# Reordering of the Scalar and Vector engine work inside each pipeline slot: held fills, reciprocal copy, context normalisation and row minimum

A Trainium2 kernel in raw Bass, reviewed for correctness before it was run.

## The reference

~~~python
import numpy as np
import jax
import jax.numpy as jnp
def _softmax(x, axis=-1):
    return jax.nn.softmax(x, axis=axis)
def _gelu(x):
    return jax.nn.gelu(x, approximate=True)
def _silu(x):
    return jax.nn.silu(x)
def _sigmoid(x):
    return jax.nn.sigmoid(x)
def _layernorm(x, axis=-1, eps=1e-05):
    m = jnp.mean(x, axis=axis, keepdims=True)
    v = jnp.var(x, axis=axis, keepdims=True)
    return (x - m) / jnp.sqrt(v + eps)
def _scatter_add(tgt, idx, src, axis=0):
    return tgt.at[idx].add(src)
def _segment_sum(src, seg, n):
    return jax.ops.segment_sum(src, seg, n)
kernel_name = 'mk_xattn_ffn_d1_seqx_r2_6088c4'
def setup_inputs(seed: int=0):
    np.random.seed(seed)
    _w = jnp.asarray
    def _rec_inputs():
        import jax
        import jax.numpy as jnp
        _rk = jax.random.key(seed)
        x = -0.0002928 + 1 * jax.random.normal(jax.random.fold_in(_rk, 1), (2, 2048, 512), jnp.float32)
        _lenS = 2048 - jax.random.randint(jax.random.fold_in(_rk, 7), (2,), 0, max(1, 2048 // 4) + 1, jnp.int32)
        _lenS2 = 128 - jax.random.randint(jax.random.fold_in(_rk, 8), (2,), 0, max(1, 128 // 4) + 1, jnp.int32)
        _ctx_1024P = jax.random.normal(jax.random.fold_in(_rk, 11), (2, 16, 512), jnp.float32)
        _ctx_1024c = jax.random.dirichlet(jax.random.fold_in(_rk, 511), 0.3 * jnp.ones((16,), jnp.float32), (2, 128))
        _ctx_1024t = jnp.einsum('bsk,bkd->bsd', _ctx_1024c, _ctx_1024P)
        _ctx_1024t = _ctx_1024t * jax.lax.rsqrt(jnp.mean(jnp.square(_ctx_1024t)) + 1e-12) * 0.953939
        ctx_1024 = -1.39393e-06 + 0.999914 * (_ctx_1024t + 0.3 * jax.random.normal(jax.random.fold_in(_rk, 611), (2, 128, 512), jnp.float32))
        _validS = jnp.arange(2048)[None, :] < _lenS[:, None]
        _validS2 = jnp.arange(128)[None, :] < _lenS2[:, None]
        _causal = jnp.tril(jnp.ones((2048, 2048), dtype=bool))
        mask_Bx1xSxS2_fk0 = jnp.where(jnp.broadcast_to(_validS2[:, None, None, :], (2, 1, 2048, 128)), 0.0, 1.0).astype(jnp.float32)
        return (x, ctx_1024, mask_Bx1xSxS2_fk0)
    x, ctx_1024, mask_Bx1xSxS2_fk0 = _rec_inputs()
    def _L0_xattn_setup():
        import jax, jax.numpy as jnp
        import numpy as np
        MODEL_SIZE = 512
        H = 16
        KEY_SIZE = MODEL_SIZE // H
        key = jax.random.key(seed)
        ks = jax.random.split(key, 12)
        B, Q, K, D = (2, 1024, 1024, MODEL_SIZE)
        s = 1.0 / np.sqrt(D)
        inp = {'decoder_output': jax.random.normal(ks[0], (B, Q, D), jnp.float32), 'encoder_output': jax.random.normal(ks[1], (B, K, D), jnp.float32), 'mask': jax.random.randint(ks[2], (B, 1, Q, K), 0, 2).astype(jnp.float32), 'wq_w': jax.random.normal(ks[3], (D, D), jnp.float32) * s, 'wq_b': jnp.zeros((D,), jnp.float32), 'wk_w': jax.random.normal(ks[4], (D, D), jnp.float32) * s, 'wk_b': jnp.zeros((D,), jnp.float32), 'wv_w': jax.random.normal(ks[5], (D, D), jnp.float32) * s, 'wv_b': jnp.zeros((D,), jnp.float32), 'wo_w': jax.random.normal(ks[6], (D, D), jnp.float32) * s, 'wo_b': jnp.zeros((D,), jnp.float32)}
        return inp
    _L0_xattn_all = _L0_xattn_setup()
    _L0_xattn_in = {k: v for k, v in _L0_xattn_all.items() if k in ('wq_w', 'wq_b', 'wk_w', 'wk_b', 'wv_w', 'wv_b', 'wo_w', 'wo_b')}
    del _L0_xattn_all
    def _L0_ffn_setup():
        import jax, jax.numpy as jnp
        import numpy as np
        B, N, D = (4, 1024, 512)
        SPARSITY = 0.01
        key = jax.random.key(seed)
        k1, k2, k3 = jax.random.split(key, 3)
        x = jax.random.normal(k1, (B, N, D), dtype=jnp.float32)
        spatial = jax.random.normal(k2, (D, D), dtype=jnp.float32) * 0.02
        freq = jnp.fft.fft(spatial, axis=-1)
        k = int(D * SPARSITY)
        mag = jnp.abs(freq)
        kth = jax.lax.top_k(mag, k)[0][:, -1:]
        w_sparse = jnp.where(mag >= kth, freq, 0.0 + 0j)
        bias = jax.random.normal(k3, (D,), dtype=jnp.float32) * 0.01
        return {'x': x, 'w_freq_real': jnp.real(w_sparse).astype(jnp.float32), 'w_freq_imag': jnp.imag(w_sparse).astype(jnp.float32), 'bias': bias}
    _L0_ffn_all = _L0_ffn_setup()
    _L0_ffn_in = {k: v for k, v in _L0_ffn_all.items() if k in ('w_freq_real', 'w_freq_imag', 'bias')}
    del _L0_ffn_all
    return {'x': x, 'ctx_1024': ctx_1024, 'mask_Bx1xSxS2_fk0': mask_Bx1xSxS2_fk0, 'L0_xattn_wq_w': _L0_xattn_in['wq_w'], 'L0_xattn_wq_b': _L0_xattn_in['wq_b'], 'L0_xattn_wk_w': _L0_xattn_in['wk_w'], 'L0_xattn_wk_b': _L0_xattn_in['wk_b'], 'L0_xattn_wv_w': _L0_xattn_in['wv_w'], 'L0_xattn_wv_b': _L0_xattn_in['wv_b'], 'L0_xattn_wo_w': _L0_xattn_in['wo_w'], 'L0_xattn_wo_b': _L0_xattn_in['wo_b'], 'L0_ffn_w_freq_real': _L0_ffn_in['w_freq_real'], 'L0_ffn_w_freq_imag': _L0_ffn_in['w_freq_imag'], 'L0_ffn_bias': _L0_ffn_in['bias']}
def reference(x, ctx_1024, mask_Bx1xSxS2_fk0, L0_xattn_wq_w, L0_xattn_wq_b, L0_xattn_wk_w, L0_xattn_wk_b, L0_xattn_wv_w, L0_xattn_wv_b, L0_xattn_wo_w, L0_xattn_wo_b, L0_ffn_w_freq_real, L0_ffn_w_freq_imag, L0_ffn_bias):
    import jax
    import jax.numpy as jnp
    def _L0_xattn_ref(decoder_output, encoder_output, mask, wq_w, wq_b, wk_w, wk_b, wv_w, wv_b, wo_w, wo_b):
        import jax, jax.numpy as jnp
        import numpy as np
        MODEL_SIZE = 512
        H = 16
        KEY_SIZE = MODEL_SIZE // H
        B, Qs, D = decoder_output.shape
        Ks = encoder_output.shape[1]
        q = decoder_output @ wq_w + wq_b
        k = encoder_output @ wk_w + wk_b
        v = encoder_output @ wv_w + wv_b
        q = q.reshape(B, Qs, H, KEY_SIZE).transpose(0, 2, 1, 3)
        k = k.reshape(B, Ks, H, KEY_SIZE).transpose(0, 2, 1, 3)
        v = v.reshape(B, Ks, H, KEY_SIZE).transpose(0, 2, 1, 3)
        score = jnp.einsum('bhqd,bhkd->bhqk', q, k) / jnp.sqrt(jnp.asarray(KEY_SIZE, (score_dtype := q.dtype)))
        score = score * mask
        score = jnp.where(score == 0, jnp.asarray(-1000000000.0, score_dtype), score)
        alignment = jax.nn.softmax(score, axis=-1)
        context = jnp.einsum('bhqk,bhkd->bhqd', alignment, v)
        context = context.transpose(0, 2, 1, 3).reshape(B, Qs, D)
        return context @ wo_w + wo_b
    def _L0_ffn_ref(x, w_freq_real, w_freq_imag, bias):
        import jax, jax.numpy as jnp
        import numpy as np
        B, N, D = (4, 1024, 512)
        SPARSITY = 0.01
        w = jax.lax.complex(w_freq_real, w_freq_imag)
        x_freq = jnp.fft.fft(x, axis=-1)
        y_freq = jnp.einsum('bnd,do->bno', x_freq, w)
        y = jnp.real(jnp.fft.ifft(y_freq, axis=-1))
        return y + bias
    x = x + _L0_xattn_ref(_layernorm(x, axis=-1), ctx_1024, mask_Bx1xSxS2_fk0, L0_xattn_wq_w, L0_xattn_wq_b, L0_xattn_wk_w, L0_xattn_wk_b, L0_xattn_wv_w, L0_xattn_wv_b, L0_xattn_wo_w, L0_xattn_wo_b)
    x = x + _L0_ffn_ref(_layernorm(x, axis=-1), L0_ffn_w_freq_real, L0_ffn_w_freq_imag, L0_ffn_bias)
    return x
_drawn_inputs = setup_inputs
def setup_inputs(seed=0):
    import zlib
    import numpy as np
    out = dict(_drawn_inputs(seed))
    spreads = {'L0_xattn_wq_b': (0.0, 0.439),
     'L0_xattn_wk_b': (0.0, 0.8),
     'L0_xattn_wv_b': (0.0, 0.1),
     'L0_xattn_wo_b': (0.0, 0.1)}
    factors = {'L0_ffn_bias': 8.0}
    for name, (base, spread) in spreads.items():
        noise = np.random.default_rng([zlib.crc32(name.encode()), seed]).standard_normal(out[name].shape)
        drawn = base * np.exp(spread * noise) if base else spread * noise
        out[name] = jnp.asarray(drawn.astype(out[name].dtype))
    for name, factor in factors.items():
        out[name] = (out[name] * factor).astype(out[name].dtype)
    return out
~~~

## The kernel before

This version passed the check below.

Parts that the change does not touch are left out, as marked.

~~~python
from contextlib import ExitStack
import concourse.bass as bass
from concourse import mybir
ALU = mybir.AluOpType
ACT = mybir.ActivationFunctionType
AX = mybir.AxisListType
F32 = mybir.dt.float32
F32R = mybir.dt.float32r
F16 = mybir.dt.float16
D = 512
NB = 2
S = 2048
KEYS = 128
CH = 256
NC = NB * S // CH
NS = 4 * NC
V0, V1 = 2, NS + 16
NEG = 1e9
MASK_SCALE = 1e-9 / 32.0 ** 0.5 / 8.0
EPS = 1e-5
NX = 7
NM = 4
NT = 2
NZ = 3
NO = 8
SQ = 8.0
SO = 16.0
def plan():
    fills, slots, held, turned = [], {}, [], {}
    lead = [("W1", 0), ("CT", 0), ("CT", 1), ("K", 0), ("ST", 0), ("Q", 0, 0), ("Q", 0, 1), ("S", 0),
            ("W1", 1), ("Q", 0, 2), ("S", 1), ("K", 1), ("Q", 0, 3), ("ST", 1), ("Q", 1, 0), ("S", 2),
# ... lines 32 to 45 left out
    for v in range(V0, V1):
# ... lines 47 to 55 left out
        for f in queries.get(v, [divmod(v + 9, 4)]):
            if f[1] == 2 and 3 <= f[0] + 1 < NC:
                late.append(("ST", f[0] + 1))
            if f[0] < NC:
                late.append(("Q",) + f)
        if 0 <= v - 3 < NS and not late:
            late.append(("R", v - 3))
        base = len(fills)
        fills += mid + late
        mids = list(range(base, base + len(mid)))
        lates = list(range(base + len(mid), len(fills)))
        if 0 <= v - 3 < NS:
            turned[v - 3] = len(fills) - 1
        items = []
        if v % 2 == 0 and 0 <= v - 4 < NS:
            items += [("PV", v - 4), ("PV", v - 3)]
        if 0 <= v - 2 < NS:
            items += [("PT", v - 2, 0), ("PT", v - 2, 1)]
        items += [("G", n) for n in mids]
        if 0 <= v + 1 < NS:
            items += [("S", v + 1, 0), ("S", v + 1, 1)]
        items += [("G", n) for n in lates]
        slots[v] = (items, held, mids)
        held = lates
    return fills, front, slots, turned
def stats_slot(c, t):
# ... lines 82 to 90 left out
def build(nc, x, xt, ctx_in, mask, wq, bq, wk, bk, wv, bv, wo, bo, lparts, tables, bf, eye, sums, pick, out):
    fills, front, slots, turned = plan()
    at = {f: n for n, f in enumerate(fills)}
    with ExitStack() as stack:
        def sem(name):
            return stack.enter_context(nc.semaphore(name))
        base = 16512
        top = nc.sbuf_usable_end
        stack.enter_context(nc.sbuf_tensor("arena", [128, (top - base) // 4 - 16], F32))
# ... lines 100 to 184 left out
        bank = [stack.enter_context(nc.psum_tensor(f"bank{i}", [128, 512], F32)) for i in range(8)]
        A, PB, CX, G = bank[0:2], bank[2:4], bank[4], bank[5:8]
# ... lines 187 to 439 left out
            def scores(s, t):
                n = 2 * s + t
                c, g = divmod(s, 4)
                if n >= 2:
                    pe.wait_ge(tt_done, n - 1)
                if c == 0:
                    pe.wait_ge(kb_hi, 4 * (g // 2 + 1))
                    pe.wait_ge(kb_lo, 4 * (g // 2 + 1))
                    pe.wait_ge(g_free, at["Q", 0, g] + 1)
                    tok = slice(128 * t, 128 * t + 128)
                    for j in range(4):
                        last = full_mm(A[n % 2][:, 128 * j:128 * j + 128],
                                       [(qh[:, 0, g, tok], kbd[:, 0, g, j, :]), (ql[:, 0, g, tok], kbd[:, 0, g, j, :]),
                                        (qh[:, 0, g, tok], kbd[:, 1, g, j, :])])
                    last.then_inc(sc_done, 1)
                    return
                if s == 4:
                    pe.wait_ge(d_ks, 12 * 16)
                if g == 0:
                    pe.wait_ge(d_q[c % 2], 12 * 16 * ((c + 1) // 2))
                for j in range(4):
                    last = pe.matmul(A[n % 2][:, 128 * j:128 * j + 128], qs[c % 2][0:96, g, j, 128 * t:128 * t + 128],
                                     ks[0:96, g, j, c // (NC // NB), :], start=True, stop=True)
                last.then_inc(sc_done, 1)
            def turn(s, f):
                n = 2 * s + f
                pe.wait_ge(ex_done, s + 1)
                if n >= 2:
                    pe.wait_ge(pt_copied, n - 1)
                for i in range(2):
                    for t in range(2):
                        a = 256 * i + 128 * t
                        last = pe.transpose(PB[f][:, a:a + 128], zs[:, s % NZ, t, 2 * f + i, :], ident[:])
                last.then_inc(pt_done, 1)
            def weigh(s):
                c, g = divmod(s, 4)
                b = c // (NC // NB)
                pe.wait_ge(pt_copied, 2 * s + 2)
                if s >= 2:
                    pe.wait_ge(cn_done, s - s % 2)
                else:
                    pe.wait_ge(g_free, at["V", 0] + 1)
                o = slice(256 * (s % 2), 256 * (s % 2) + 256)
                for j in range(4):
                    h = 32 * (4 * g + j)
                    last = pe.matmul(CX[32 * j:32 * j + 32, o], vs[:, b, h:h + 32],
                                     pt[:, s % 2, j, :], start=True, stop=True)
                last.then_inc(pv_done, 1)
            def zeros(count):
                for i in range(count):
                    pe.matmul(CX[:, 0:256], qh[:, 1, 0, 0:128], qh[:, 1, 1, :], start=True, stop=True)
            pe.wait_ge(p_zero, 3)
            zeros(28)
            for item in front + [i for v in range(V0, V1) for i in slots[v][0]]:
                if item[0] == "S":
                    scores(*item[1:])
                elif item[0] == "G":
                    if fills[item[1]] == ("K", 0):
                        zeros(10)
                    fill(item[1])
                elif item[0] == "PT":
                    turn(*item[1:])
                else:
                    weigh(item[1])
        @block.scalar
        def _(act):
            def stat_copy(src, c):
                if c == 0:
                    act.wait_ge(p_zero, 3)
                return act.copy(srow[0:64, c % 2], src[0:64, 256:512])
            def hi(n):
                kind, c, *rest = fills[n]
                if kind == "ST":
                    act.wait_ge(g_done, n + 1)
                    stat_copy(G[n % 3], c).then_inc(st_done, 1)
                if n not in hi_count:
                    return
                f = rest[0] if rest else 0
                src = G[n % 3]
                act.wait_ge(g_done, n + 1)
                if kind in ("U", "M"):
                    if c >= 2 or kind == "M":
                        act.wait_ge(g_free, (at[kind, c - 2] if c >= 2 else at["U", c + 2]) + 1)
                    last = act.copy(od[:, c % 2], src[:, 256:512])
                elif kind == "K":
                    if c == 0:
                        act.wait_ge(d_b, 16)
                    for i in range(2):
                        g = 2 * c + i
                        last = act.activation(kh[:, g].rearrange("p b k -> p (b k)"), src[:, 256 * i:256 * i + 256],
                                              ACT.Identity, bias=bkc[:, g:g + 1])
                elif kind == "W1":
                    last = act.copy(wz[:, 256 * c:256 * c + 256], src[:, 0:256])
                elif kind == "Q":
                    if f == 0 and c == 2:
                        act.wait_ge(sc_done, 8)
                    if f == 0 and c >= 3:
                        act.wait_ge(d_q[c % 2], 12 * 16 * ((c - 1) // 2))
                    last = act.copy(qh[:, c % 2, f, :], src[:, 0:256])
                last.then_inc(g_hi, 1)
            def high_m(c):
                act.wait_ge(g_free, at["M", c] + 1)
                act.activation(mh[:, c, :], mf[:], ACT.Identity, scale=SO / D).then_inc(m_hi, 1)
            def split_hi(c):
                act.wait_ge(d_xt[c % NT], 16 * (c // NT + 1))
                if c >= 2:
                    act.wait_ge(g_done, at["Q", c - 2, 3] + 1)
                act.copy(xth[:, c % 2], xtr[:, c % NT]).then_inc(h1_done, 1)
            def norm_hi2(c, t):
                n = tile_of(c, t)
                act.wait_ge(g_free, at["WO", c, t] + 1)
                if c >= 1:
                    act.wait_ge(d_t2[t], 32 * c)
                act.copy(x1nh[:, t], x1[:, n % NO, :]).then_inc(h2_done, 1)
            def exps(s, t):
                if t == 0:
                    act.wait_ge(p_nb, s + 1)
                for j in range(4):
                    z = zs[:, s % NZ, t, j, :]
                    i = 4 * t + j
                    last = act.activation(z, z, ACT.Exp, bias=nbias[:, s % 4, i:i + 1], scale=-NEG,
                                          accum_out=zsum[:, s % 4, i:i + 1])
                if t == 1:
                    last.then_inc(ex_done, 1)
            def copy_pt(s, f):
                act.wait_ge(pt_done, 2 * s + f + 1)
                if f == 0 and s >= 2:
                    act.wait_ge(pv_done, s - 1)
                act.copy(pt[:, s % 2, 2 * f:2 * f + 2, :], PB[f][:]).then_inc(pt_copied, 1)
            def copy_rec(s):
                act.wait_ge(g_done, turned[s] + 1)
                if s >= 2:
                    act.wait_ge(cn_done, s - 1)
                act.copy(rec[:, s % 2, :], G[turned[s] % 3][:, 256:512]).then_inc(rc_done, 1)
            def ctx_hi(s):
                c, g = divmod(s, 4)
                act.wait_ge(cn_done, s + 1)
                if g == 0 and c >= 2:
                    act.wait_ge(g_done, at["WO", c - 2, 1] + 1)
                act.copy(ch[:, c % 2, g, :], cn[:, s % 2, :]).then_inc(ch_done, 1)
            act.dma_start(bkc[:], bk).then_inc(d_b, 16)
            act.dma_start(selh[:], sums).then_inc(d_sel, 16)
            act.dma_start(selb[:], pick).then_inc(d_sel, 16)
            act.wait_ge(b_zero, 1)
            act.dma_start(bqb[0:1, :], bq.rearrange("(o n) -> o n", o=1)).then_inc(d_sel, 16)
            def high_q(i):
                n = slice(256 * i, 256 * i + 256)
                act.wait_ge(d_wq[i], 16)
                act.activation(wqh[:, :, n], wqs[:, :, n], ACT.Identity, scale=SQ).then_inc(w_hi, 1)
            high_q(0)
            split_hi(0)
            hi(at["W1", 0])
            hi(at["K", 0])
            hi(at["ST", 0])
            high_q(1)
            hi(at["Q", 0, 0])
            hi(at["Q", 0, 1])
            split_hi(1)
            hi(at["W1", 1])
            hi(at["Q", 0, 2])
            exps(0, 0)
            hi(at["K", 1])
            exps(0, 1)
            hi(at["Q", 0, 3])
            hi(at["ST", 1])
            split_hi(2)
            hi(at["Q", 1, 0])
            exps(1, 0)
            hi(at["Q", 1, 1])
            exps(1, 1)
            hi(at["Q", 1, 2])
            hi(at["Q", 1, 3])
            for v in range(V0, V1):
                c, r = divmod(v, 4)
                held, mids = slots[v][1:]
                if 0 <= v - 4 < NS:
                    copy_rec(v - 4)
                if 2 <= v - 1 < NS:
                    exps(v - 1, 0)
                if 0 <= v - 2 < NS:
                    copy_pt(v - 2, 0)
                    copy_pt(v - 2, 1)
                if v == 2:
                    act.wait_ge(d_wo, 16)
                    act.activation(wos[:], wos[:], ACT.Identity, scale=SO).then_inc(w_sc, 1)
                    act.wait_ge(w_sc, 1)
                    act.copy(woh[:], wos[:]).then_inc(w_hi, 1)
                if 2 <= v - 1 < NS:
                    exps(v - 1, 1)
                if 0 <= v - 4 < NS:
                    ctx_hi(v - 4)
                if 0 <= v - 9 < 4:
                    high_m(v - 9)
                for n in held + mids:
                    hi(n)
                if r == 1 and 0 <= c - 2 < NC:
                    norm_hi2(c - 2, 0)
                if r == 2 and 0 <= c - 2 < NC:
                    norm_hi2(c - 2, 1)
                for a in range(3, NC):
                    if hi_slot(a) == v:
                        split_hi(a)
        @block.vector
        def _(dve):
            def lo(n):
                kind, c, *rest = fills[n]
                f = rest[0] if rest else 0
                src = G[n % 3]
                if n in hi_count:
                    dve.wait_ge(g_hi, hi_count[n])
                elif kind == "ST":
                    dve.wait_ge(st_done, c + 1)
                else:
                    dve.wait_ge(g_done, n + 1)
                if kind == "CT":
                    last = dve.tensor_copy(cxt[:, :, c], src[:].rearrange("p (k n) -> p k n", k=4))
                elif kind == "V":
                    dve.wait_ge(d_bv, 16)
                    last = dve.tensor_tensor(vs[:, c, :], src[:], bvb[:], ALU.add)
                elif kind == "U":
                    dve.wait_ge(o_lo, 2)
                    dve.bn_stats(stu[:], src[:, 0:256]).then_inc(u_done, 1)
                    dve.wait_ge(u_done, 2 * c + 1)
                    dve.bn_aggr(agu[:], stu[:]).then_inc(u_done, 1)
                    dve.wait_ge(u_done, 2 * c + 2)
                    for i, o in enumerate((ALU.add, ALU.subtract)):
                        last = dve.scalar_tensor_tensor(out=us[:, c, 256 * i:256 * i + 256], in0=src[:, 0:256],
                                                        scalar=agu[:, 0:1], in1=od[:, c % 2], op0=ALU.subtract, op1=o)
                elif kind == "M":
                    if c >= 1:
                        dve.wait_ge(m_lo, c)
                    for i, o in enumerate((ALU.add, ALU.subtract)):
                        last = dve.tensor_tensor(mf[:, 256 * i:256 * i + 256], src[:, 0:256], od[:, c % 2], o)
                elif kind == "K":
                    for i in range(2):
                        g = 2 * c + i
                        last = dve.scalar_tensor_tensor(
                            out=kl[:, g].rearrange("p b k -> p (b k)"), in0=src[:, 256 * i:256 * i + 256],
                            scalar=bkc[:, g:g + 1], in1=kh[:, g].rearrange("p b k -> p (b k)"),
                            op0=ALU.add, op1=ALU.subtract)
                elif kind == "W1":
                    z = wz[32:64, 256 * c:256 * c + 256]
                    dve.tensor_tensor(z, src[32:64, 0:256], z, ALU.subtract).then_inc(wz_lo, 1)
                    dve.wait_ge(wz_lo, c + 1)
                    dve.engine_nop().then_inc(g_free, 1)
                    return
                elif kind in ("ST", "R"):
                    dve.engine_nop().then_inc(g_free, 1)
                    return
                elif kind == "Q":
                    last = dve.tensor_tensor(ql[:, c % 2, f, :], src[:, 0:256], qh[:, c % 2, f, :], ALU.subtract)
                elif kind == "WO":
                    n1 = tile_of(c, f)
                    dve.wait_ge(p_xb, n1 + 1)
                    if n1 >= NO:
                        dve.wait_ge(d_o[n1 % NO], 16 * (n1 // NO))
                    last = dve.scalar_tensor_tensor(out=x1[:, n1 % NO, :], in0=src[:], scalar=1.0 / SO,
                                                    in1=xs[:, c % NX, f, :], op0=ALU.mult, op1=ALU.add)
                elif kind == "FF":
                    n1 = tile_of(c, f)
                    dve.wait_ge(p_x1b, n1 + 1)
                    last = dve.scalar_tensor_tensor(out=x1[:, n1 % NO, :], in0=src[:], scalar=rs2[:, n1 % NO:n1 % NO + 1],
                                                    in1=x1[:, n1 % NO, :], op0=ALU.mult, op1=ALU.add)
                last.then_inc(g_free, 1)
            def low_m(c):
                dve.wait_ge(m_hi, c + 1)
                dve.scalar_tensor_tensor(out=ml[:, c, :], in0=mf[:], scalar=SO / D, in1=mh[:, c, :],
                                         op0=ALU.mult, op1=ALU.subtract).then_inc(m_lo, 1)
            def mask_mul(s, t):
                n = 2 * s + t
                c = s // 4
                dve.wait_ge(sc_done, n + 1)
                dve.wait_ge(p_ms, c + 1)
                if t == 0 and s >= NZ:
                    dve.wait_ge(pt_done, 2 * (s - NZ) + 2)
                dve.tensor_tensor(zs[:, s % NZ, t], A[n % 2][:].rearrange("p (h k) -> p h k", h=4),
                                  ms[:, c % NM, t, :].unsqueeze(1).broadcast_to([128, 4, KEYS]),
                                  ALU.mult).then_inc(tt_done, 1)
            def zero_to_neg(s):
                z = zs[:, s % NZ].rearrange("p t h k -> p (t h k)")
                dve.wait_ge(tt_done, 2 * s + 2)
                dve.scalar_tensor_tensor(out=z, in0=z, scalar=0.0, in1=z, op0=ALU.is_equal,
                                         op1=ALU.subtract).then_inc(eq_done, 1)
            def least(s):
                dve.wait_ge(eq_done, s + 1)
                dve.tensor_reduce(nmin[:, s % 4, :], zs[:, s % NZ].rearrange("p t h k -> p (t h) k"),
                                  AX.X, ALU.min).then_inc(mn_done, 1)
            def recip(s):
                dve.wait_ge(ex_done, s + 1)
                dve.reciprocal(rz[:, s % 4, :], zsum[:, s % 4, :]).then_inc(rz_done, 1)
            def ctx_norm(s):
                dve.wait_ge(rc_done, s + 1)
                dve.wait_ge(pv_done, s - s % 2 + 2)
                if s >= 2:
                    dve.wait_ge(p_cl, s - 1)
                dve.tensor_tensor(cn[:, s % 2, :], CX[:, 256 * (s % 2):256 * (s % 2) + 256], rec[:, s % 2, :], ALU.mult).then_inc(cn_done, 1)
            def split_lo0():
                dve.wait_ge(h1_done, 1)
                dve.tensor_tensor(xtl[:, 0], xtr[:, 0], xth[:, 0], ALU.subtract).then_inc(l0_done, 1)
            def stats1(c, t):
                n = tile_of(c, t)
                if t == 0:
                    dve.wait_ge(d_x[c % NX], 16 * (c // NX + 1))
                    if c >= 2:
                        dve.wait_ge(p_st, c - 1)
                if n >= 2:
                    dve.wait_ge(a1_done, n - 1)
                dve.bn_stats(st1[:, t, :], xs[:, c % NX, t, :]).then_inc(s1_done, 1)
            def mean1(c, t):
                n = tile_of(c, t)
                dve.wait_ge(s1_done, n + 1)
                dve.bn_aggr(ag1[:, c % 2, t, :], st1[:, t, :]).then_inc(a1_done, 1)
            def fold(n):
                q, i = divmod(n, 3)
                o1, o2 = ((ALU.add, ALU.add), (ALU.subtract, ALU.add),
                          (ALU.add, ALU.subtract), (ALU.subtract, ALU.subtract))[q]
                a, b, o = ((0, 1, o1), (2, 3, o1), (0, 2, o2))[i]
                if i == 0:
                    dve.wait_ge(d_lp[q], 16)
                if i == 2:
                    dve.wait_ge(l_hi, n - 6)
                a, b = 4 * q + a, 4 * q + b
                dve.tensor_tensor(lp[:, a, :], lp[:, a, :], lp[:, b, :], o).then_inc(l_hi, 1)
            def last_lo2(t):
                n = tile_of(NC - 1, t)
                dve.wait_ge(h2_done, n + 1)
                dve.tensor_tensor(x1nl[:, t], x1[:, n % NO, :], x1nh[:, t], ALU.subtract).then_inc(l2_done, 1)
            def moments(c):
                for stats in (stats1, mean1):
                    for t in range(2):
                        stats(c, t)
            def spread_k(h):
                dve.wait_ge(p_kz, 1)
                dve.wait_ge(g_free, at["K", h] + 1)
                for j in range(4):
                    q = slice(32 * j, 32 * j + 32)
                    dve.tensor_copy(kbd[q, 1, 2 * h:2 * h + 2, j, :], kl[q, 2 * h:2 * h + 2, 0, :]).then_inc(kb_lo, 1)
            def stats2(c, t):
                n = tile_of(c, t)
                dve.wait_ge(g_free, at["WO", c, t] + 1)
                if n >= 2:
                    dve.wait_ge(p_r2, n - 1)
                dve.bn_stats(st2[:, t, :], x1[:, n % NO, :]).then_inc(s2_done, 1)
            def mean2(c, t):
                n = tile_of(c, t)
                dve.wait_ge(s2_done, n + 1)
                dve.bn_aggr(ag2[:, t, :], st2[:, t, :]).then_inc(a2_done, 1)
            def low_q(i):
                n = slice(256 * i, 256 * i + 256)
                dve.wait_ge(w_hi, i + 1)
                dve.scalar_tensor_tensor(out=wql[:, :, n], in0=wqs[:, :, n], scalar=SQ, in1=wqh[:, :, n],
                                         op0=ALU.mult, op1=ALU.subtract).then_inc(w_lo, 1)
            dve.memset(bqb[:], 0.0).then_inc(b_zero, 1)
            low_q(0)
            moments(0)
            lo(at["W1", 0])
            lo(at["CT", 0])
            lo(at["CT", 1])
            split_lo0()
            moments(1)
            lo(at["K", 0])
            spread_k(0)
            lo(at["ST", 0])
            lo(at["Q", 0, 0])
            lo(at["Q", 0, 1])
            low_q(1)
            mask_mul(0, 0)
            mask_mul(0, 1)
            lo(at["W1", 1])
            zero_to_neg(0)
            least(0)
            lo(at["Q", 0, 2])
            moments(2)
            mask_mul(1, 0)
            mask_mul(1, 1)
            zero_to_neg(1)
            lo(at["K", 1])
            spread_k(1)
            least(1)
            lo(at["Q", 0, 3])
            lo(at["ST", 1])
            moments(3)
            lo(at["Q", 1, 0])
            lo(at["Q", 1, 1])
            lo(at["Q", 1, 2])
            lo(at["Q", 1, 3])
            for v in range(V0, V1):
                c, r = divmod(v, 4)
                held, mids = slots[v][1:]
                if 0 <= v < NS:
                    mask_mul(v, 0)
                    mask_mul(v, 1)
                if 0 <= v < NS:
                    zero_to_neg(v)
                if 0 <= v - 4 < NS:
                    ctx_norm(v - 4)
                if 0 <= v < NS:
                    least(v)
                if 0 <= v - 9 < 4:
                    low_m(v - 9)
                for n in held + mids:
                    lo(n)
                tasks = []
                tasks += [(stats1, mean1, a, t) for a in range(4, NC) for t in range(2) if stats_slot(a, t) == v]
                if r == 0 and 0 <= c - 2 < NC:
                    tasks.append((stats2, mean2, c - 2, 0))
                if r == 1 and 0 <= c - 2 < NC:
                    tasks.append((stats2, mean2, c - 2, 1))
                for stats, _, *ct in tasks:
                    stats(*ct)
                if 0 <= v - 2 < NS:
                    recip(v - 2)
                for _, mean, *ct in tasks:
                    mean(*ct)
                if c - 2 == NC - 1 and r < 2:
                    last_lo2(r)
                if v in (3, 4):
                    for n in range(3 * v - 3, 3 * v):
                        fold(n)
        @block.gpsimd
        def _(pool):
            small = [0]
            def step(ins):
                small[0] += 1
                ins.then_inc(p_sm, 1)
                pool.wait_ge(p_sm, small[0])
            def stat_cols(c):
                pool.wait_ge(a1_done, 2 * c + 2)
                a = ag1[:, c % 2]
                step(pool.tensor_scalar(ve1[:], a[:, :, 1], EPS, None, ALU.add))
                if c >= 4:
                    pool.wait_ge(p_ms, c - 3)
                pool.tensor_tensor(rs1[:, c % 4], ve1[:], half[:, 0], ALU.pow)
                step(pool.tensor_tensor(a[:, :, 1], ve1[:], half[:, 1], ALU.pow))
                step(pool.tensor_copy(h16[:], a))
                if c >= 2:
                    pool.wait_ge(st_done, c - 1)
                z = stok[:, c % 2, :, 0:64].rearrange("p t (u w) -> p t u w", u=2)[:, :, :, 0:2]
                step(pool.tensor_copy(z, h16[:].unsqueeze(2).broadcast_to([128, 2, 2, 2])))
                pool.tensor_tensor(stok[:, c % 2, :, 2:4], a, h16[:], ALU.subtract).then_inc(p_st, 1)
            def split_lo(c):
                pool.wait_ge(h1_done, c + 1)
                pool.tensor_tensor(xtl[:, c % 2], xtr[:, c % NT], xth[:, c % 2], ALU.subtract).then_inc(p_l1, 1)
            def add_bo(c, t):
                if c == 0 and t == 0:
                    pool.wait_ge(d_bb, 2 * 16)
                pool.wait_ge(a1_done, 2 * c + t + 1)
                z = xs[:, c % NX, t, :]
                pool.tensor_tensor(z, z, bob[:], ALU.add).then_inc(p_xb, 1)
            def rstd2(c, t):
                n = tile_of(c, t)
                pool.wait_ge(a2_done, n + 1)
                step(pool.tensor_scalar(ve2[:, t:t + 1], ag2[:, t, 1:2], EPS, SO * SO, ALU.add, ALU.mult))
                if n >= NO:
                    pool.wait_ge(g_free, at["FF", (n - NO) // 2, t] + 1)
                pool.tensor_tensor(rs2[:, n % NO:n % NO + 1], ve2[:, t:t + 1], half[:, 0, 0:1], ALU.pow).then_inc(p_r2, 1)
            def norm_lo2(c, t):
                n = tile_of(c, t)
                pool.wait_ge(h2_done, n + 1)
                pool.tensor_tensor(x1nl[:, t], x1[:, n % NO, :], x1nh[:, t], ALU.subtract).then_inc(p_l2, 1)
            def add_bf(c, t):
                n = tile_of(c, t)
                pool.wait_ge(s2_done, n + 1)
                if c == NC - 1:
                    pool.wait_ge(l2_done, t + 1)
                else:
                    pool.wait_ge(p_l2, n + 1)
                pool.wait_ge(p_r2, n + 1)
                z = x1[:, n % NO, :]
                pool.tensor_tensor(z, z, bfb[:], ALU.add).then_inc(p_x1b, 1)
            def scale_mask(c):
                pool.wait_ge(d_m[c % NM], 16 * (c // NM + 1))
                pool.wait_ge(p_st, c + 1)
                for t in range(2):
                    z = ms[:, c % NM, t]
                    last = pool.tensor_scalar(z, z, rs1[:, c % 4, t:t + 1], MASK_SCALE, ALU.mult, ALU.mult)
                last.then_inc(p_ms, 1)
            def bias(s):
                pool.wait_ge(mn_done, s + 1)
                if s >= 4:
                    pool.wait_ge(ex_done, s - 3)
                pool.tensor_scalar(nbias[:, s % 4, :], nmin[:, s % 4, :], NEG, None, ALU.mult).then_inc(p_nb, 1)
            def spread(s):
                pool.wait_ge(rz_done, s + 1)
                if s >= 2:
                    pool.wait_ge(g_done, turned[s - 2] + 1)
                pool.tensor_copy(rzb[:, s % 2], rz[:, s % 4, :].unsqueeze(2).broadcast_to([128, 8, 32])).then_inc(p_rz, 1)
            def ctx_lo(s):
                c, g = divmod(s, 4)
                pool.wait_ge(ch_done, s + 1)
                pool.tensor_tensor(cl[:, c % 2, g, :], cn[:, s % 2, :], ch[:, c % 2, g, :],
                                   ALU.subtract).then_inc(p_cl, 1)
            def fold(n):
                q, i = divmod(n, 3)
                o1, o2 = ((ALU.add, ALU.add), (ALU.subtract, ALU.add),
                          (ALU.add, ALU.subtract), (ALU.subtract, ALU.subtract))[q]
                a, b, o = ((0, 1, o1), (2, 3, o1), (0, 2, o2))[i]
                if i == 0:
                    pool.wait_ge(d_lp[q], 16)
                if i == 2:
                    pool.wait_ge(l_done, n)
                a, b = 4 * q + a, 4 * q + b
                pool.tensor_tensor(lp[:, a, :], lp[:, a, :], lp[:, b, :], o).then_inc(l_done, 1)
            def last_lo2(t):
                n = tile_of(NC - 1, t)
                pool.wait_ge(h2_done, n + 1)
                pool.tensor_tensor(x1nl[:, t], x1[:, n % NO, :], x1nh[:, t], ALU.subtract).then_inc(l2_done, 1)
            def low_o():
                pool.wait_ge(w_hi, 3)
                for i in range(2):
                    k = slice(2 * i, 2 * i + 2)
                    pool.tensor_tensor(wol[:, k], wos[:, k], woh[:, k], ALU.subtract).then_inc(o_lo, 1)
            def spread_k(h):
                pool.wait_ge(g_hi, hi_count[at["K", h]])
                for j in range(4):
                    q = slice(32 * j, 32 * j + 32)
                    pool.tensor_copy(kbd[q, 0, 2 * h:2 * h + 2, j, :],
                                     kh[q, 2 * h:2 * h + 2, 0, :]).then_inc(kb_hi, 1)
                    pool.wait_ge(kb_hi, 4 * h + j + 1)
            pool.memset(half[:, 0], -0.5).then_inc(p_const, 1)
            pool.memset(half[:, 1], 0.5).then_inc(p_const, 1)
            pool.memset(qh[:, 1, 0:2], 0.0).then_inc(p_zero, 1)
            pool.memset(stok[:], 0.0).then_inc(p_zero, 1)
            pool.memset(srow[:], 0.0).then_inc(p_zero, 1)
            pool.memset(kbd[:], 0.0).then_inc(p_kz, 1)
            pool.wait_ge(p_const, 2)
            pool.wait_ge(p_zero, 3)
            pool.wait_ge(p_kz, 1)
            stat_cols(0)
            scale_mask(0)
            pool.wait_ge(p_ms, 1)
            spread_k(0)
            stat_cols(1)
            split_lo(1)
            fold(0)
            fold(1)
            bias(0)
            fold(2)
            fold(3)
            pool.wait_ge(l_done, 4)
            spread_k(1)
            bias(1)
            scale_mask(1)
            stat_cols(2)
            split_lo(2)
            fold(4)
            fold(5)
            for v in range(V0, V1):
                c, r = divmod(v, 4)
                if 0 <= v - 3 < NS:
                    spread(v - 3)
                for a in range(5, NC):
                    if small_slot(a) == v:
                        stat_cols(a)
                if r == 1 and 0 <= c - 3 < NC:
                    add_bf(c - 3, 0)
                    add_bf(c - 3, 1)
                if r == 1 and 0 <= c - 2 < NC:
                    rstd2(c - 2, 0)
                if r == 2 and 0 <= c - 2 < NC:
                    rstd2(c - 2, 1)
                if r == 2 and 0 <= c - 2 < NC - 1:
                    norm_lo2(c - 2, 0)
                if r == 3 and 0 <= c - 2 < NC - 1:
                    norm_lo2(c - 2, 1)
                if 0 <= v < NS:
                    bias(v)
                if 0 <= v - 4 < NS:
                    ctx_lo(v - 4)
                for a in (3, 4):
                    if small_slot(a) == v:
                        stat_cols(a)
                for a in range(NC):
                    if bo_slot(a) == v:
                        add_bo(a, 0)
                        add_bo(a, 1)
# ... lines 1016 to 1062 left out
def kernel(x, ctx_1024, mask_Bx1xSxS2_fk0, L0_xattn_wq_w, L0_xattn_wq_b, L0_xattn_wk_w, L0_xattn_wk_b,
# ... lines 1064 to 1079 left out
    args = [nc.dram_tensor(n, a.shape, mybir.dt.from_np(a.dtype), kind="ExternalInput").ap()
            for n, a in arrays.items()]
    args.append(nc.dram_tensor("out_0", (NB, S, D), F32, kind="ExternalOutput").ap())
# ... lines 1083 to 1086 left out
~~~

## The change

The change shortens the critical path of each steady-state slot. ACT now runs the next exponentials, the `copy_pt` copies and the high halves of the fills held over from the previous slot before it copies the transposed reciprocals. DVE finds the row minimum and finishes the held fills before `ctx_norm`. The three G banks should return to the tensor engine sooner, and the minimum should reach the softmax bias sooner, with no arithmetic changed.

~~~diff
--- before.py
+++ after.py
@@ -611,15 +611,17 @@
             hi(at["Q", 1, 3])
             for v in range(V0, V1):
                 c, r = divmod(v, 4)
                 held, mids = slots[v][1:]
-                if 0 <= v - 4 < NS:
-                    copy_rec(v - 4)
                 if 2 <= v - 1 < NS:
                     exps(v - 1, 0)
                 if 0 <= v - 2 < NS:
                     copy_pt(v - 2, 0)
                     copy_pt(v - 2, 1)
+                for n in held:
+                    hi(n)
+                if 0 <= v - 4 < NS:
+                    copy_rec(v - 4)
                 if v == 2:
                     act.wait_ge(d_wo, 16)
                     act.activation(wos[:], wos[:], ACT.Identity, scale=SO).then_inc(w_sc, 1)
                     act.wait_ge(w_sc, 1)
@@ -629,9 +631,9 @@
                 if 0 <= v - 4 < NS:
                     ctx_hi(v - 4)
                 if 0 <= v - 9 < 4:
                     high_m(v - 9)
-                for n in held + mids:
+                for n in mids:
                     hi(n)
                 if r == 1 and 0 <= c - 2 < NC:
                     norm_hi2(c - 2, 0)
                 if r == 2 and 0 <= c - 2 < NC:
@@ -830,15 +832,17 @@
                     mask_mul(v, 0)
                     mask_mul(v, 1)
                 if 0 <= v < NS:
                     zero_to_neg(v)
+                if 0 <= v < NS:
+                    least(v)
+                for n in held:
+                    lo(n)
                 if 0 <= v - 4 < NS:
                     ctx_norm(v - 4)
-                if 0 <= v < NS:
-                    least(v)
                 if 0 <= v - 9 < 4:
                     low_m(v - 9)
-                for n in held + mids:
+                for n in mids:
                     lo(n)
                 tasks = []
                 tasks += [(stats1, mean1, a, t) for a in range(4, NC) for t in range(2) if stats_slot(a, t) == v]
                 if r == 0 and 0 <= c - 2 < NC:
~~~

## The check

The check is the build for the chip, then a run in the instruction-level simulator with its race detector on. The run must end, and the outputs must be finite and agree with the reference within bounds. The ways it can end:

A. it passes
B. a data race: two accesses to the same memory (SBUF, PSUM or DRAM) that nothing orders, a PSUM bank conflict among them
C. a semaphore race: a wait that different increments can meet, or an increment or clear that is not ordered with a wait and can change what the wait sees
D. deadlock or hang: instructions wait on each other for ever, whether the build finds the cycle, the simulator stops, or the run times out
E. NaN or inf turns up in an output or on the way
F. wrong values: finite, but they differ from the reference by more than the check allows
G. a read of memory that was never written or still holds another tile's data, or an access out of bounds
H. the build refuses the kernel: no space, an operand or instruction that the hardware rules do not allow, or a check of the builder such as low-precision accumulation
I. the chip stops the program with an error

## The review, before the run

**Reciprocal half of a G bank (least trust).** `turned[v - 3] = len(fills) - 1` ties the reciprocals of step s to the last fill of slot s+3. That fill is a `Q` (columns 0:256) or a bare `R`. `copy_rec` reads columns 256:512 of the same bank, `G[turned[s] % 3][:, 256:512]`. So n = turned[v-4] is the last member of `held` in slot v.

Before the change, two program orders kept the bank alive:
- For `Q`, ACT ran `copy_rec(v - 4)` ahead of `hi(n)`. The `g_hi` increment, and then DVE's `g_free`, therefore implied that the copy was finished.
- For `R`, `lo` only waits for `g_done` and issues `dve.engine_nop().then_inc(g_free, 1)`. Safety came from `ctx_norm(v - 4)` standing earlier on DVE with `dve.wait_ge(rc_done, s + 1)`.

The change reverses both. ACT now runs `hi(n)`, raises `g_hi`, and only then runs `copy_rec`. DVE runs `lo(n)`, raises `g_free`, and only then reaches the `rc_done` wait. No visible wait makes the release of bank n%3 follow the ACT read.

**Can PE reach fill n+3 in time?** Slot v+1 is mostly covered. `turn(v-1)` waits `ex_done` ≥ v, which follows `exps(v-1, 1)`, and that follows `copy_rec(v-4)` on ACT. One danger is a slot v with three or more fills.

Take v=9. Default `late` is `ST` 5 and `Q` (4,2), since divmod(18,4)=(4,2). `lo(M,1)` needs `m_lo` ≥ 1 from `low_m(0)` at v=9, and must precede `high_m(1)` at v=10. `M` 1 is therefore almost certainly a mid of slot 9. `stats2(0,1)` also wants `WO` (0,1) by then.

Fill n+3 is thus `ST` 5 or `Q` (4,2) with its reciprocal part. Either writes columns 256:512 of the bank that `copy_rec(5)` reads. The usual three-bank wait is `g_free` ≥ n+1, now met without `copy_rec`. `scores(10)` waits only on `tt_done`, and the weigh wait `cn_done` covers only steps up to v-5. The ACT read and the PE write are unordered.

**Same bank, two readers.** After `hi(n)`, DVE `lo(n)` reads `src[:, 0:256]` while ACT `copy_rec` reads 256:512 of the same bank. Nothing orders them and both start on the same event. The Trainium skill's PSUM page counts read against read on one bank and quadrant as a collision. The old order excluded this.

**Checked and safe:**
- Semaphore totals: every increment remains, once per trip. `g_free` and `g_hi` still count in fill order because held precedes mids.
- Deadlock: `hi(held)` needs only PE work of slot v-1 plus old `d_q` counts. `lo(held)` needs that `hi`. `copy_pt(v-2)` needs PE slot v, which needs `cn_done` only for v-5. No cycle appears if `M` is a mid; `M` 1 in `held` of slot 9 would block on `m_lo`.
- `nmin`: `least(v)` moves earlier, but `mask_mul(v,0)` waits for `turn(v-3)`, which follows `exps(v-3)`, `p_nb` and `bias(v-4)`.
- `rec`: `copy_rec` still waits `cn_done` ≥ s-1. `cn` still waits `p_cl`.
- CX: `ctx_norm` still waits for both halves through `pv_done`.
- `srow`, `qh`, `ql`: overwrite guards are unchanged.
- Shapes, dtypes, initialisation and arithmetic are unchanged.

**Doubt.** The body of `fill` is not shown. A PE wait on `rc_done` there would close the write race, though not the two-reader overlap. The bare release in the `R` branch of `lo` suggests that the protection was program order.

Chances: A 15%, B 77%, C 1%, D 3%, E 0.5%, F 2%, G 0.5%, H 0.5%, I 0.5%.

Forecast: B.

## The result

The version failed with a data race.

~~~text
PsumBankConflict: PSUM bank conflict (core 0): DVE READ(bank6) and the earlier Activation READ(bank6) both use PSUM bank 6, partitions 0-31, and nothing orders them: the earlier instruction is Activation instruction #68 and engine DVE is only synchronized with Activation instructions through #67. Two engines may not access one 2048-byte PSUM bank within the same 32-partition quadrant at the same time, reads included and whether or not their bytes overlap (here partitions 0-127 on Activation and 0-127 on DVE): the bank is one single-ported RAM per partition and the hardware does not arbitrate. On trn2 the NEFF runs to completion and NRT reports TRAINIUM_NC_ERROR_TYPE_PSUM_COLLISION (NRT_EXEC_COMPLETED_WITH_ERR, code 1004), a colliding read can return corrupted data and a colliding Activation or DVE write is mostly dropped; measured for every pairing of a PE write, an Activation read or write and a DVE read or write in one block, clean across quadrants and across banks. Order the two with a semaphore wait, or put them on different banks. (neuron-cc's scheduler fences such pairs, in a pass concourse does not run; Tile serializes the accesses to each PSUM bank.)
Prior Instruction I-5241 : ACT TensorCopy wait:S[g_done]>=23 out=[dt.float32@rec_70_set:[[512, 128], [1, 256]]] in=[dt.float32@bank6_set+256:[[512, 128], [1, 256]]]  update:S[rc_done]++1
Current Instruction I-6901 : DVE TensorTensor wait:S[g_hi]>=15 out=[dt.float16@ql_61_set+512:[[2048, 128], [1, 256]]] in=[dt.float32@bank6_set:[[512, 128], [1, 256]], dt.float16@qh_60_set+512:[[2048, 128], [1, 256]]] op=AluOpType.subtract  update:S[g_free]++1
~~~

## The repair

A later version passed the same check. Against the failing version:

~~~diff
--- before.py
+++ after.py
@@ -611,22 +611,22 @@
             hi(at["Q", 1, 3])
             for v in range(V0, V1):
                 c, r = divmod(v, 4)
                 held, mids = slots[v][1:]
                 if 2 <= v - 1 < NS:
                     exps(v - 1, 0)
                 if 0 <= v - 2 < NS:
                     copy_pt(v - 2, 0)
                     copy_pt(v - 2, 1)
+                if 0 <= v - 4 < NS:
+                    copy_rec(v - 4)
                 for n in held:
                     hi(n)
-                if 0 <= v - 4 < NS:
-                    copy_rec(v - 4)
                 if v == 2:
                     act.wait_ge(d_wo, 16)
                     act.activation(wos[:], wos[:], ACT.Identity, scale=SO).then_inc(w_sc, 1)
                     act.wait_ge(w_sc, 1)
                     act.copy(woh[:], wos[:]).then_inc(w_hi, 1)
                 if 2 <= v - 1 < NS:
                     exps(v - 1, 1)
                 if 0 <= v - 4 < NS:
                     ctx_hi(v - 4)
@@ -680,18 +680,20 @@
                             scalar=bkc[:, g:g + 1], in1=kh[:, g].rearrange("p b k -> p (b k)"),
                             op0=ALU.add, op1=ALU.subtract)
                 elif kind == "W1":
                     z = wz[32:64, 256 * c:256 * c + 256]
                     dve.tensor_tensor(z, src[32:64, 0:256], z, ALU.subtract).then_inc(wz_lo, 1)
                     dve.wait_ge(wz_lo, c + 1)
                     dve.engine_nop().then_inc(g_free, 1)
                     return
                 elif kind in ("ST", "R"):
+                    if kind == "R":
+                        dve.wait_ge(rc_done, c + 1)
                     dve.engine_nop().then_inc(g_free, 1)
                     return
                 elif kind == "Q":
                     last = dve.tensor_tensor(ql[:, c % 2, f, :], src[:, 0:256], qh[:, c % 2, f, :], ALU.subtract)
                 elif kind == "WO":
                     n1 = tile_of(c, f)
                     dve.wait_ge(p_xb, n1 + 1)
                     if n1 >= NO:
                         dve.wait_ge(d_o[n1 % NO], 16 * (n1 // NO))
~~~

## Which parts matter

Each of these was run through the same check:

- only the part of the repair at lines 620 to 623 (from `for n in held:`) of the failing version: failed with a data race ("PsumBankConflict: PSUM bank conflict (core 0): PE WRITE(bank5) and the earlier Activation READ(bank5) both use PSUM bank 5, partitions 0-31, and nothing orders them: the earlier instruction is Activation instruction #916 and engine PE is only synchronized with Activation instructions through #914. Two engines may not access one 2048-byte PSUM bank within the same 32-partition quadrant at the same time, reads included and whether or not their bytes overlap (here partitions 0-127 on Activation and 0-127 on PE): the bank is one single-ported RAM per partiti")
- only the part of the repair at lines 689 to 689 (from `dve.engine_nop().then_inc(g_free, 1)`) of the failing version: failed with a data race, as before

## Why

**The shared bank.** `turned[v - 3] = len(fills) - 1` puts the reciprocals of a step into the last fill of a slot. In the code shown that fill is a `Q` or a bare `R`. For a `Q`, `hi` and `lo` read columns 0:256 of its bank; for an `R` neither reads it. `copy_rec` reads columns 256:512, `G[turned[s] % 3][:, 256:512]`. Three parties therefore touch one PSUM bank: ACT (twice for a `Q`, once for an `R`), DVE once for a `Q`, and PE when the bank is refilled.

**What ordered them before.** ACT ran `copy_rec(v - 4)` at the top of the slot, ahead of `hi(n)` for the held fills. For a `Q`, `lo` waits `dve.wait_ge(g_hi, hi_count[n])`, so seeing that count meant `copy_rec` was done. For an `R`, `lo` waits only on `g_done` and issues `dve.engine_nop().then_inc(g_free, 1)`. It was safe because `ctx_norm(v - 4)`, with `dve.wait_ge(rc_done, s + 1)`, stood earlier on DVE.

**What the change did.** ACT now runs `for n in held: hi(n)` and then `copy_rec(v - 4)`. DVE runs `for n in held: lo(n)` and then `ctx_norm(v - 4)`. Both orders are reversed.

**The message.** The ACT copy waits `S[g_done]>=23`, so its fill is number 22. 22 % 3 = 1, and `G[1]` is bank 6. It reads `bank6_set+256` and increments `rc_done`, so it is `copy_rec`. The DVE instruction reads `bank6_set` and `qh_60_set+512` and subtracts into `ql_61_set+512`, so it is the `Q` branch of `lo`. Its wait is `S[g_hi]>=15`. DVE is synchronised with ACT through #67, and the copy is #68. That fits the new order, where `hi` of the last held fill stands directly ahead of `copy_rec`. After #67 both engines may read bank 6 together.

**The repair.** It has two parts, and the runs show that both are needed.

- Moving `copy_rec` back ahead of the held `hi` loop restores the order for `Q`. `g_hi` for that fill again follows the copy, so DVE's read follows it, and so does `g_free`. Alone it failed with "PE WRITE(bank5) and the earlier Activation READ(bank5)". The ACT readers of G banks in the code shown are `hi` and `copy_rec`. Each `hi` read is passed on to `lo` through `g_hi` or `st_done` before `g_free`. That leaves `copy_rec` of an `R` fill, whose `lo` frees the bank with no wait on ACT.
- `dve.wait_ge(rc_done, c + 1)` for `R` closes that. For `("R", v - 3)` the variable `c` is the step s, and `copy_rec(s)` raises `rc_done` to s + 1. Alone it failed as before, since it does nothing for `Q`.

Both are cures: each adds real ordering between the accesses. The earlier `least`, the split of `held + mids` into two loops, and `ctx_norm` after the held `lo` calls all remain in the passing version, so they do no harm once the two orders are restored. `ctx_norm` moving did remove the cover that `R` relied on, which is why the explicit wait was needed.

**Not settled.** The second message does not print its instructions, so the `R` reading comes from the code. With the default rule, `R` begins when `divmod(v + 9, 4)` reaches 16, at v = 55, but part of `plan` is left out. Whether PE could also have overwritten a `Q` bank in the failing version was not run separately.

## On a chip

Yes, it can do harm if the two accesses overlap in time. The Trainium skill's PSUM page reports that two engines on one bank and quadrant, two reads included, raise an error status while the run still completes, and that colliding readers mostly get wrong data. How often these two would overlap on a chip is not shown.

## The review in hindsight

The forecast was right. The deciding step was asking what made the release of a G bank follow `copy_rec`, and finding that for `Q` and for `R` it rested on program order around a semaphore, both orders now reversed. The section "Same bank, two readers" describes the very pair that the tool printed.

Two weaknesses are real. The review ranked the PE overwrite as the least trusted place and gave the two-reader overlap a short paragraph after it. Yet that overlap needed no count of fills at all, because `hi(n)` followed by `copy_rec` is visible in the diff.

The worked example then followed a `Q` at v=9 and rested on the place of `M` 1 in a part of the plan that is left out. The `R` case, whose lost protection the review had stated correctly a few lines earlier, got no worked example. By the part run it needed its own wait.

## What to carry to other kernels

When instructions are reordered inside one engine's stream, list every access that was ordered only because another instruction with a semaphore stood before or after it, and check each again. Where two consumers share one PSUM bank, check that the increment that frees the bank follows both, and that readers on different engines are ordered against each other, even if they read different columns. Check each kind of work that uses the bank: here `Q` and `R` had different protections, and mending one left the other racing.
